# Reordering a hand-synchronised DLRM tower: start-up loads and waits, gather release, PE warm-up, and the first tile's Gram matmuls interleaved with layer 1

A Trainium2 kernel in raw Bass, reviewed for correctness before it was run.

## The reference

~~~python
import numpy as np
import jax
import jax.numpy as jnp
def _softmax(x, axis=-1):
    return jax.nn.softmax(x, axis=axis)
def _gelu(x):
    return jax.nn.gelu(x, approximate=True)
def _silu(x):
    return jax.nn.silu(x)
def _sigmoid(x):
    return jax.nn.sigmoid(x)
def _layernorm(x, axis=-1, eps=1e-05):
    m = jnp.mean(x, axis=axis, keepdims=True)
    v = jnp.var(x, axis=axis, keepdims=True)
    return (x - m) / jnp.sqrt(v + eps)
def _scatter_add(tgt, idx, src, axis=0):
    return tgt.at[idx].add(src)
def _segment_sum(src, seg, n):
    return jax.ops.segment_sum(src, seg, n)
kernel_name = 'mk_dlrm_tower_d1_rec_r8_2a03e6'
def setup_inputs(seed: int=0):
    np.random.seed(seed)
    _w = jnp.asarray
    def _rec_inputs():
        import jax
        import jax.numpy as jnp
        _tk = jax.random.key(seed)
        ids = jnp.stack([jax.random.randint(jax.random.fold_in(_tk, 200 + f), (2048,), 0, v, jnp.int32) for f, v in enumerate([1000, 1000, 125000, 1000, 12500, 1250, 1000, 12500, 1000, 1000, 1250, 1250, 1000, 1000, 1250, 1000, 1250, 1000, 1000, 1250, 1250, 12500, 1250, 1000, 12500, 1000])], axis=1)
        tbl_0 = 0.05 * jax.random.normal(jax.random.fold_in(_tk, 500 + 0), (1000, 128), jnp.float32)
        tbl_1 = 0.05 * jax.random.normal(jax.random.fold_in(_tk, 500 + 1), (1000, 128), jnp.float32)
        tbl_2 = 0.05 * jax.random.normal(jax.random.fold_in(_tk, 500 + 2), (125000, 128), jnp.float32)
        tbl_3 = 0.05 * jax.random.normal(jax.random.fold_in(_tk, 500 + 3), (1000, 128), jnp.float32)
        tbl_4 = 0.05 * jax.random.normal(jax.random.fold_in(_tk, 500 + 4), (12500, 128), jnp.float32)
        tbl_5 = 0.05 * jax.random.normal(jax.random.fold_in(_tk, 500 + 5), (1250, 128), jnp.float32)
        tbl_6 = 0.05 * jax.random.normal(jax.random.fold_in(_tk, 500 + 6), (1000, 128), jnp.float32)
        tbl_7 = 0.05 * jax.random.normal(jax.random.fold_in(_tk, 500 + 7), (12500, 128), jnp.float32)
        tbl_8 = 0.05 * jax.random.normal(jax.random.fold_in(_tk, 500 + 8), (1000, 128), jnp.float32)
        tbl_9 = 0.05 * jax.random.normal(jax.random.fold_in(_tk, 500 + 9), (1000, 128), jnp.float32)
        tbl_10 = 0.05 * jax.random.normal(jax.random.fold_in(_tk, 500 + 10), (1250, 128), jnp.float32)
        tbl_11 = 0.05 * jax.random.normal(jax.random.fold_in(_tk, 500 + 11), (1250, 128), jnp.float32)
        tbl_12 = 0.05 * jax.random.normal(jax.random.fold_in(_tk, 500 + 12), (1000, 128), jnp.float32)
        tbl_13 = 0.05 * jax.random.normal(jax.random.fold_in(_tk, 500 + 13), (1000, 128), jnp.float32)
        tbl_14 = 0.05 * jax.random.normal(jax.random.fold_in(_tk, 500 + 14), (1250, 128), jnp.float32)
        tbl_15 = 0.05 * jax.random.normal(jax.random.fold_in(_tk, 500 + 15), (1000, 128), jnp.float32)
        tbl_16 = 0.05 * jax.random.normal(jax.random.fold_in(_tk, 500 + 16), (1250, 128), jnp.float32)
        tbl_17 = 0.05 * jax.random.normal(jax.random.fold_in(_tk, 500 + 17), (1000, 128), jnp.float32)
        tbl_18 = 0.05 * jax.random.normal(jax.random.fold_in(_tk, 500 + 18), (1000, 128), jnp.float32)
        tbl_19 = 0.05 * jax.random.normal(jax.random.fold_in(_tk, 500 + 19), (1250, 128), jnp.float32)
        tbl_20 = 0.05 * jax.random.normal(jax.random.fold_in(_tk, 500 + 20), (1250, 128), jnp.float32)
        tbl_21 = 0.05 * jax.random.normal(jax.random.fold_in(_tk, 500 + 21), (12500, 128), jnp.float32)
        tbl_22 = 0.05 * jax.random.normal(jax.random.fold_in(_tk, 500 + 22), (1250, 128), jnp.float32)
        tbl_23 = 0.05 * jax.random.normal(jax.random.fold_in(_tk, 500 + 23), (1000, 128), jnp.float32)
        tbl_24 = 0.05 * jax.random.normal(jax.random.fold_in(_tk, 500 + 24), (12500, 128), jnp.float32)
        tbl_25 = 0.05 * jax.random.normal(jax.random.fold_in(_tk, 500 + 25), (1000, 128), jnp.float32)
        _rk = jax.random.fold_in(_tk, 7)
        r_dense_features = 7.22013e-05 + 1.00017 * jax.random.normal(jax.random.fold_in(_rk, 101), (2048, 128), jnp.float32)
        W_top1 = 0.0456912 * jax.random.normal(jax.random.fold_in(_tk, 801), (479, 512), jnp.float32)
        W_top2 = 0.0441942 * jax.random.normal(jax.random.fold_in(_tk, 802), (512, 256), jnp.float32)
        W_top3 = 0.0625 * jax.random.normal(jax.random.fold_in(_tk, 803), (256, 1), jnp.float32)
        b_top1 = jnp.zeros((512,), jnp.float32)
        b_top2 = jnp.zeros((256,), jnp.float32)
        return (r_dense_features, ids, tbl_0, tbl_1, tbl_2, tbl_3, tbl_4, tbl_5, tbl_6, tbl_7, tbl_8, tbl_9, tbl_10, tbl_11, tbl_12, tbl_13, tbl_14, tbl_15, tbl_16, tbl_17, tbl_18, tbl_19, tbl_20, tbl_21, tbl_22, tbl_23, tbl_24, tbl_25, W_top1, b_top1, W_top2, b_top2, W_top3)
    r_dense_features, ids, tbl_0, tbl_1, tbl_2, tbl_3, tbl_4, tbl_5, tbl_6, tbl_7, tbl_8, tbl_9, tbl_10, tbl_11, tbl_12, tbl_13, tbl_14, tbl_15, tbl_16, tbl_17, tbl_18, tbl_19, tbl_20, tbl_21, tbl_22, tbl_23, tbl_24, tbl_25, W_top1, b_top1, W_top2, b_top2, W_top3 = _rec_inputs()
    def _L0_rec_setup():
        import jax, jax.numpy as jnp
        import numpy as np
        FEATURE_NUM = 27
        key = jax.random.key(seed)
        k1, k2 = jax.random.split(key)
        B, N, D = (8192, FEATURE_NUM - 1, 128)
        dense_features = jax.random.normal(k1, (B, D), dtype=jnp.float32)
        sparse_features = jax.random.normal(k2, (B, N, D), dtype=jnp.float32)
        return {'dense_features': dense_features, 'sparse_features': sparse_features}
    _L0_rec_all = _L0_rec_setup()
    _L0_rec_in = {k: v for k, v in _L0_rec_all.items() if k in ()}
    del _L0_rec_all
    return {'r_dense_features': r_dense_features, 'ids': ids, 'tbl_0': tbl_0, 'tbl_1': tbl_1, 'tbl_2': tbl_2, 'tbl_3': tbl_3, 'tbl_4': tbl_4, 'tbl_5': tbl_5, 'tbl_6': tbl_6, 'tbl_7': tbl_7, 'tbl_8': tbl_8, 'tbl_9': tbl_9, 'tbl_10': tbl_10, 'tbl_11': tbl_11, 'tbl_12': tbl_12, 'tbl_13': tbl_13, 'tbl_14': tbl_14, 'tbl_15': tbl_15, 'tbl_16': tbl_16, 'tbl_17': tbl_17, 'tbl_18': tbl_18, 'tbl_19': tbl_19, 'tbl_20': tbl_20, 'tbl_21': tbl_21, 'tbl_22': tbl_22, 'tbl_23': tbl_23, 'tbl_24': tbl_24, 'tbl_25': tbl_25, 'W_top1': W_top1, 'b_top1': b_top1, 'W_top2': W_top2, 'b_top2': b_top2, 'W_top3': W_top3}
def reference(r_dense_features, ids, tbl_0, tbl_1, tbl_2, tbl_3, tbl_4, tbl_5, tbl_6, tbl_7, tbl_8, tbl_9, tbl_10, tbl_11, tbl_12, tbl_13, tbl_14, tbl_15, tbl_16, tbl_17, tbl_18, tbl_19, tbl_20, tbl_21, tbl_22, tbl_23, tbl_24, tbl_25, W_top1, b_top1, W_top2, b_top2, W_top3):
    import jax
    import jax.numpy as jnp
    def _L0_rec_ref(dense_features, sparse_features):
        import jax, jax.numpy as jnp
        import numpy as np
        FEATURE_NUM = 27
        combined = jnp.concatenate([dense_features[:, None, :], sparse_features], axis=1)
        interactions = jnp.einsum('bfd,bgd->bfg', combined, combined)
        iu, ju = jnp.triu_indices(FEATURE_NUM, k=1)
        return interactions[:, iu, ju]
    e = jnp.stack([tbl_0[ids[:, 0]], tbl_1[ids[:, 1]], tbl_2[ids[:, 2]], tbl_3[ids[:, 3]], tbl_4[ids[:, 4]], tbl_5[ids[:, 5]], tbl_6[ids[:, 6]], tbl_7[ids[:, 7]], tbl_8[ids[:, 8]], tbl_9[ids[:, 9]], tbl_10[ids[:, 10]], tbl_11[ids[:, 11]], tbl_12[ids[:, 12]], tbl_13[ids[:, 13]], tbl_14[ids[:, 14]], tbl_15[ids[:, 15]], tbl_16[ids[:, 16]], tbl_17[ids[:, 17]], tbl_18[ids[:, 18]], tbl_19[ids[:, 19]], tbl_20[ids[:, 20]], tbl_21[ids[:, 21]], tbl_22[ids[:, 22]], tbl_23[ids[:, 23]], tbl_24[ids[:, 24]], tbl_25[ids[:, 25]]], axis=1)
    z = _L0_rec_ref(r_dense_features, e)
    z = z.reshape(z.shape[0], -1)
    h = jnp.concatenate([z, r_dense_features], axis=1)
    h = jnp.maximum(h @ W_top1 + b_top1, 0.0)
    h = jnp.maximum(h @ W_top2 + b_top2, 0.0)
    y = h @ W_top3
    return y
_drawn_inputs = setup_inputs
def setup_inputs(seed=0):
    import zlib
    import numpy as np
    out = dict(_drawn_inputs(seed))
    spreads = {'b_top1': (0.0, 0.1), 'b_top2': (0.0, 0.1)}
    factors = {}
    for name, (base, spread) in spreads.items():
        noise = np.random.default_rng([zlib.crc32(name.encode()), seed]).standard_normal(out[name].shape)
        drawn = base * np.exp(spread * noise) if base else spread * noise
        out[name] = jnp.asarray(drawn.astype(out[name].dtype))
    for name, factor in factors.items():
        out[name] = (out[name] * factor).astype(out[name].dtype)
    return out
~~~

## The kernel before

This version passed the check below.

~~~python
import concourse.bass as bass
from concourse import mybir
from contextlib import ExitStack
NUM_HOT = 10
def dlrm_tower(nc, ids, dense, tables, ident, hot_ids, hot_tables, hot_rows, w1, b1, w2, b2, w3, out):
    fp32 = mybir.dt.float32
    fp32r = mybir.dt.float32r
    i16 = mybir.dt.int16
    i32 = mybir.dt.int32
    ALU = mybir.AluOpType
    ACT = mybir.ActivationFunctionType
    P = 128
    TILES = ids.shape[1]
    TURNS = TILES // 2
    NC = len(tables)
    NH = len(hot_tables)
    NR = NC + 1
    NF = NR + NH
    D = dense.shape[2]
    NJ = NF - 1
    HALF_K = 16
    SB = 2 * P
    HP_ROWS, HC = hot_rows.shape
    SLOTS = 4
    N1, N2 = w1.shape[1], w2.shape[1]
    C1, C2 = N1 // P, N2 // P
    PIECES, FILL = pair_pieces(NF)
    ZC = len(FILL)
    ZP = max(FILL)
    MOVED = 16 * len(PIECES)
    RELUS = C1 + C2
    GROUPS = [list(range(g, min(g + 4, NR))) for g in range(0, NR, 4)]
    NG = len(GROUPS)
    IDS_A = SLOTS
    PAIRS_HOT = NH // 2
    assert NH % 2 == 0 and NG == 5 and PAIRS_HOT == 5 and C1 == 4 and C2 == 2
    TILE0 = [("hot", 0), ("hot", 1), ("rows", 0, 0), ("hot", 2), ("rows", 0, 1), ("hot", 3), ("rows", 0, 2),
             ("hot", 4), ("rows", 0, 3), ("rows", 0, 4)]
    TILE1 = [("rows", 1, g) for g in range(NG)]
    UNITS = TILE0 + TILE1
    U = len(UNITS)
    BANKS = 3
    assert U % BANKS == 0
    STEPS = (TILE0[:9] + [("round_pairs",)] + TILE0[9:] + [("gram", 0), ("layer", "1a")] + TILE1[:1]
             + [("layer", "1b")] + TILE1[1:2] + [("dense",), ("layer", "2")] + TILE1[2:3] + [("layer", "3")]
             + TILE1[3:] + [("gram", 1)])
    ctx = ExitStack()
    with ctx:
        def sb(name, shape, dt=fp32):
            return ctx.enter_context(nc.sbuf_tensor(name, shape, dt))
        def sem(name):
            return ctx.enter_context(nc.semaphore(name))
        base = nc.sbuf_base
        lows = sb("lows", [P, NH * HC * D + (ZC + 1) * N1])
        hot_raw = lows[:, 0:NH * HC * D].rearrange("p (f c d) -> p f c d", f=NH, c=HC)
        w1_raw = lows[:, NH * HC * D:].rearrange("p (c n) -> p c n", n=N1)
        at = (base + 31) // 32 * 32
        hot_lo = nc.alloc_sbuf_tensor_at("hot_lo", [P, NH, HC, D], fp32r, offset=at)
        w1_lo = nc.alloc_sbuf_tensor_at("w1_lo", [P, ZC + 1, N1], fp32r, offset=at + NH * HC * D * 4)
        idx = sb("idx", [P, TILES, NC], i32)
        rows = [sb(f"rows{t}", [P, NR, D]) for t in range(2)]
        feats = sb("feats", [D, 2, P, NF])
        dense_hi = sb("dense_hi", [D, SB], fp32r)
        dense_lo = sb("dense_lo", [D, SB], fp32r)
        gram = sb("gram", [P, NJ * P])
        pairs = sb("pairs", [P, ZC, SB])
        pairs_hi = sb("pairs_hi", [P, ZC, SB], fp32r)
        pairs_lo = sb("pairs_lo", [P, ZC, SB], fp32r)
        h1 = sb("h1", [P, C1, SB])
        h2 = h1[:, 0:C2, :]
        ident_sb = sb("ident_sb", [P, P])
        w1_hi = sb("w1_hi", [P, ZC + 1, N1], fp32r)
        w2_sb = sb("w2_sb", [P, C1, N2])
        w3_sb = sb("w3_sb", [P, C2])
        b1_sb = sb("b1_sb", [P, C1])
        b2_sb = sb("b2_sb", [P, C2])
        hot_hi = sb("hot_hi", [P, NH, HC, D], fp32r)
        onehot = [sb(f"onehot{n}", [P, HC, SB], fp32r) for n in range(SLOTS)]
        hot_rows_sb = sb("hot_rows_sb", [P, HC])
        ids_b = sb("ids_b", [P, NH, SB], i16)
        y = gram[64:65, 0:TURNS * SB]
        psum = ctx.enter_context(nc.psum_tensor("psum", [P, 8, 512], fp32))
        FP, ROWS_P, GP, HP = (0, 1, 2), 3, (4, 5), (6, 7)
        idx_in = sem("idx_in")
        dense_in = [sem(f"dense_in{t}") for t in range(2)]
        gathered = [[sem(f"gathered{t}_{g}") for g in range(NG)] for t in range(2)]
        raw_in = [sem(f"raw_in{f}") for f in range(NH)]
        ids_in = [sem(f"ids_in{n}") for n in range(2)]
        consts_in = sem("consts_in")
        weights_in = sem("weights_in")
        raw_w1_in = sem("raw_w1_in")
        w1_rounded = sem("w1_rounded")
        w1_split = sem("w1_split")
        zeroed = sem("zeroed")
        pairs_rounded = sem("pairs_rounded")
        pairs_split = sem("pairs_split")
        dense_rounded = sem("dense_rounded")
        dense_split = sem("dense_split")
        hot_rounded = sem("hot_rounded")
        hot_split = sem("hot_split")
        row_numbers = sem("row_numbers")
        compared = sem("compared")
        hot_done = sem("hot_done")
        rows_done = sem("rows_done")
        feats_out = sem("feats_out")
        gram_done = [sem(f"gram_done{h}") for h in range(2)]
        gram_out = [sem(f"gram_out{h}") for h in range(2)]
        pairs_in = [sem(f"pairs_in{t}") for t in range(2)]
        mlp_a = sem("mlp_a")
        mlp_b = sem("mlp_b")
        relu_out = sem("relu_out")
        y_out = sem("y_out")
        stored = sem("stored")
        block = ctx.enter_context(nc.Block())
        def place(*unit):
            n = UNITS.index(unit)
            return n, FP[n % BANKS]
        def wait_feats(eng, s, *unit):
            eng.wait_ge(feats_out, U * s + place(*unit)[0] + 1)
        def wait_rows(eng, s, t, g):
            eng.wait_ge(rows_done, 2 * NG * s + NG * t + g + 1)
        def copy_gram(eng, copy, h, s, t, first):
            dst = gram[0:NJ, :].rearrange("i (j q h k) -> i j q h k", j=NJ, q=4, h=2)
            if t == 1:
                eng.wait_ge(pairs_in[0], MOVED * (s + 1))
            elif not first:
                eng.wait_ge(pairs_in[1], MOVED * s)
            eng.wait_ge(gram_done[h], 2 * s + t + 1)
            for q in range(4):
                copy(dst[:, :, q, h, :],
                     psum[32 * q:32 * q + NJ, GP[h], 0:HALF_K * NJ].rearrange(
                         "i (k j) -> i j k", j=NJ)).then_inc(gram_out[h], 1)
        def move_pairs(eng, t, pieces):
            for c, p0, n, j0, w in pieces:
                eng.dma_start(pairs[p0:p0 + n * w, c, t * P:(t + 1) * P],
                              gram[0:n, (j0 - 1) * P:(j0 - 1 + w) * P].rearrange(
                                  "i (j b) -> i j b", j=w)).then_inc(pairs_in[t], 16)
        LAST_HERE = PIECES[0::2]
        LAST_ACT = PIECES[1::2]
        @block.sync
        def _(sp):
            def load_ids(s, part):
                a, b = ((0, IDS_A), (IDS_A, NH))[part]
                if s > 0:
                    sp.wait_ge(compared, NH * (s - 1) + b)
                sp.dma_start(ids_b[:, a:b, :],
                             hot_ids[a:b, s * SB:(s + 1) * SB].rearrange("(o f) b -> o f b", o=1).to_broadcast(
                                 [P, b - a, SB])).then_inc(ids_in[part], 16)
            def load_dense(s, t):
                if s > 0:
                    wait_rows(sp, s - 1, t, 0)
                sp.dma_start(rows[t][:, 0, :], dense[2 * s + t, :, :]).then_inc(dense_in[t], 16)
            def wait_gram(s, t):
                if s == 0 and t == 0:
                    sp.wait_ge(zeroed, 1)
                elif s > 0:
                    sp.wait_ge(pairs_split, s)
                for h in range(2):
                    sp.wait_ge(gram_out[h], 4 * (2 * s + t + 1))
            def load_table(f):
                src = hot_tables[f].rearrange("(p c) d -> p c d", c=HC)
                for a, b in ((0, 112), (112, HP_ROWS)):
                    sp.dma_start(hot_raw[a:b, f, :, :], src[a:b, :, :]).then_inc(raw_in[f], 16)
            sp.dma_start(idx[:, :, :], ids).then_inc(idx_in, 16)
            sp.dma_start(hot_rows_sb[0:HP_ROWS, :], hot_rows).then_inc(consts_in, 16)
            load_table(0)
            load_ids(0, 0)
            load_table(1)
            sp.dma_start(ident_sb[:, :], ident).then_inc(consts_in, 16)
            load_dense(0, 0)
            load_table(2)
            load_table(3)
            load_ids(0, 1)
            load_dense(0, 1)
            for f in range(4, NH):
                load_table(f)
            sp.dma_start(w1_raw, w1.rearrange("(c p) n -> p c n", p=P)).then_inc(raw_w1_in, 16)
            sp.dma_start(w2_sb[:, :, :], w2.rearrange("(c p) n -> p c n", p=P)).then_inc(weights_in, 16)
            sp.dma_start(w3_sb[:, :], w3).then_inc(weights_in, 16)
            sp.dma_start(b1_sb[:, :], b1).then_inc(weights_in, 16)
            sp.dma_start(b2_sb[:, :], b2).then_inc(weights_in, 16)
            for s in range(TURNS):
                if s + 1 < TURNS:
                    load_ids(s + 1, 0)
                    load_dense(s + 1, 0)
                wait_gram(s, 0)
                move_pairs(sp, 0, PIECES)
                if s + 1 < TURNS:
                    load_ids(s + 1, 1)
                    load_dense(s + 1, 1)
                wait_gram(s, 1)
                move_pairs(sp, 1, PIECES if s + 1 < TURNS else LAST_HERE)
            sp.wait_ge(y_out, TURNS)
            sp.dma_start(out, y).then_inc(stored, 16)
            sp.wait_ge(stored, 16)
        @block.gpsimd
        def _(pool):
            pool.wait_ge(idx_in, 16)
            for s in range(TURNS):
                for t in range(2):
                    if s > 0:
                        wait_rows(pool, s - 1, t, NG - 1)
                    for g, features in enumerate(GROUPS):
                        for f in features:
                            if f > 0:
                                pool.indirect_dma_start(
                                    out=rows[t][:, f, :], out_offset=None, in_=tables[f - 1],
                                    in_offset=bass.IndirectOffsetOnAxis(ap=idx[:, 2 * s + t, f - 1:f], axis=0),
                                ).then_inc(gathered[t][g], 16)
        @block.vector
        def _(dve):
            def copy(o, x):
                return nc.vector.tensor_copy(o, x)
            def rest(f):
                dve.wait_ge(hot_rounded, f + 1)
                nc.vector.tensor_tensor(hot_lo[0:HP_ROWS, f, :, :].rearrange("p c d -> p (c d)"),
                                        hot_raw[0:HP_ROWS, f, :, :].rearrange("p c d -> p (c d)"),
                                        hot_hi[0:HP_ROWS, f, :, :].rearrange("p c d -> p (c d)").bitcast(fp32),
                                        ALU.subtract).then_inc(hot_split, 1)
            def compare(s, f, first):
                if f == 0 or f == IDS_A:
                    dve.wait_ge(ids_in[f // IDS_A], 16 * (s + 1))
                if f >= SLOTS:
                    dve.wait_ge(hot_done, NH * s + f - SLOTS + 1)
                elif not first:
                    dve.wait_ge(hot_done, NH * (s - 1) + (NH - 1 - (NH - 1 - f) % SLOTS) + 1)
                nc.vector.tensor_tensor(
                    onehot[f % SLOTS][0:HP_ROWS, :, :],
                    ids_b[0:HP_ROWS, f:f + 1, :].to_broadcast([HP_ROWS, HC, SB]),
                    psum[0:HP_ROWS, ROWS_P, 0:HC].rearrange("p (c o) -> p c o", o=1).to_broadcast(
                        [HP_ROWS, HC, SB]),
                    ALU.is_equal).then_inc(compared, 1)
            def rest_of_pairs(s):
                dve.wait_ge(pairs_rounded, s + 1)
                nc.vector.tensor_tensor(pairs_lo[0:ZP, :, :].rearrange("p c b -> p (c b)"),
                                        pairs[0:ZP, :, :].rearrange("p c b -> p (c b)"),
                                        pairs_hi[0:ZP, :, :].rearrange("p c b -> p (c b)").bitcast(fp32),
                                        ALU.subtract).then_inc(pairs_split, 1)
            def rest_of_dense(s):
                dve.wait_ge(dense_rounded, s + 1)
                nc.vector.tensor_tensor(dense_lo[:, :],
                                        feats[:, :, :, 0].rearrange("d t n -> d (t n)"),
                                        dense_hi[:, :].bitcast(fp32),
                                        ALU.subtract).then_inc(dense_split, 1)
            def turn(s, first, last):
                for f in range(SLOTS, NH):
                    if first:
                        rest(f)
                    compare(s, f, first)
                if first:
                    dve.wait_ge(w1_rounded, 1)
                    nc.vector.tensor_tensor(w1_lo[:, :, :].rearrange("p c n -> p (c n)"),
                                            w1_raw.rearrange("p c n -> p (c n)"),
                                            w1_hi[:, :, :].rearrange("p c n -> p (c n)").bitcast(fp32),
                                            ALU.subtract).then_inc(w1_split, 1)
                else:
                    rest_of_pairs(s - 1)
                if not last:
                    compare(s + 1, 0, False)
                copy_gram(dve, copy, 1, s, 0, first)
                if not last:
                    compare(s + 1, 1, False)
                    compare(s + 1, 2, False)
                rest_of_dense(s)
                if not last:
                    compare(s + 1, 3, False)
                copy_gram(dve, copy, 1, s, 1, first)
            nc.vector.memset(pairs[:, :, :], 0.0).then_inc(zeroed, 1)
            dve.wait_ge(row_numbers, 1)
            for f in range(SLOTS):
                rest(f)
                compare(0, f, True)
            turn(0, True, False)
            with dve.Fori(1, TURNS - 1) as s:
                turn(s, False, False)
            turn(TURNS - 1, False, True)
            rest_of_pairs(TURNS - 1)
        @block.scalar
        def _(act):
            def copy(o, x):
                return nc.scalar.activation(o, x, ACT.Copy)
            def round_hot(f):
                act.wait_ge(raw_in[f], 32)
                copy(hot_hi[0:HP_ROWS, f, :, :].rearrange("p c d -> p (c d)"),
                     hot_raw[0:HP_ROWS, f, :, :].rearrange("p c d -> p (c d)")).then_inc(hot_rounded, 1)
            def round_w1():
                act.wait_ge(raw_w1_in, 16)
                copy(w1_hi[:, :, :].rearrange("p c n -> p (c n)"),
                     w1_raw.rearrange("p c n -> p (c n)")).then_inc(w1_rounded, 1)
            def round_pairs(s):
                for t in range(2):
                    act.wait_ge(pairs_in[t], MOVED * (s + 1))
                copy(pairs_hi[0:ZP, :, :].rearrange("p c b -> p (c b)"),
                     pairs[0:ZP, :, :].rearrange("p c b -> p (c b)")).then_inc(pairs_rounded, 1)
            def copy_hot(s, u):
                n, bank = place("hot", u)
                act.wait_ge(hot_done, NH * s + 2 * u + 2)
                copy(feats[:, :, :, NR + 2 * u:NR + 2 * u + 2].rearrange("d t n f -> d (t n) f"),
                     psum[:, bank, :].rearrange("d (f n) -> d n f", f=2)).then_inc(feats_out, 1)
            def copy_rows(s, t, g, first):
                n, bank = place("rows", t, g)
                w = len(GROUPS[g])
                wait_rows(act, s, t, g)
                if g == 0 and not first:
                    act.wait_ge(dense_split, s)
                copy(feats[:, t, :, 4 * g:4 * g + w],
                     psum[:, bank, 0:w * P].rearrange("d (f n) -> d n f", f=w)).then_inc(feats_out, 1)
            def round_dense(s):
                for t in range(2):
                    wait_feats(act, s, "rows", t, 0)
                copy(dense_hi[:, :], feats[:, :, :, 0].rearrange("d t n -> d (t n)")).then_inc(dense_rounded, 1)
            def relu(dst, bias, bank, chunks):
                for n, c in enumerate(chunks):
                    nc.scalar.activation(dst[:, c, :], psum[:, bank, n * SB:(n + 1) * SB], ACT.Relu,
                                         bias=bias[:, c:c + 1]).then_inc(relu_out, 1)
            def layer1a(s):
                act.wait_ge(mlp_a, 2 * s + 1)
                relu(h1, b1_sb, HP[0], (0, 1))
            def layer1b(s):
                act.wait_ge(mlp_b, 2 * s + 1)
                relu(h1, b1_sb, HP[1], (2, 3))
            def layer2(s):
                act.wait_ge(mlp_a, 2 * s + 2)
                relu(h2, b2_sb, HP[0], (0, 1))
            def layer3(s):
                act.wait_ge(mlp_b, 2 * s + 2)
                copy(y[:, bass.ds(s * SB, SB)], psum[0:1, HP[1], 0:SB]).then_inc(y_out, 1)
            layers = {"1a": layer1a, "1b": layer1b, "2": layer2, "3": layer3}
            def turn(s, first):
                for kind, *n in STEPS:
                    if kind == "hot":
                        copy_hot(s, *n)
                        if first:
                            for f in (2 * n[0] + SLOTS, 2 * n[0] + SLOTS + 1):
                                if f < NH:
                                    round_hot(f)
                            if n[0] == PAIRS_HOT - 1:
                                round_w1()
                    elif kind == "rows":
                        copy_rows(s, *n, first)
                    elif kind == "gram":
                        copy_gram(act, copy, 0, s, *n, first)
                    elif kind == "dense":
                        round_dense(s)
                    elif kind == "round_pairs" and not first:
                        round_pairs(s - 1)
                    elif kind == "layer" and not first:
                        layers[n[0]](s - 1)
            act.wait_ge(consts_in, 16 * 2)
            copy(psum[0:HP_ROWS, ROWS_P, 0:HC], hot_rows_sb[0:HP_ROWS, :]).then_inc(row_numbers, 1)
            for f in range(SLOTS):
                round_hot(f)
            turn(0, True)
            act.wait_ge(weights_in, 16 * 4)
            with act.Fori(1, TURNS) as s:
                turn(s, False)
            for h in range(2):
                act.wait_ge(gram_out[h], 8 * TURNS)
            move_pairs(act, 1, LAST_ACT)
            round_pairs(TURNS - 1)
            for layer in layers.values():
                layer(TURNS - 1)
        @block.tensor
        def _(pe):
            def wait_bank(s, n):
                if not (isinstance(s, int) and U * s + n < BANKS):
                    pe.wait_ge(feats_out, U * s + n - BANKS + 1)
            def hot(s, u, first):
                n, bank = place("hot", u)
                wait_bank(s, n)
                for f in (2 * u, 2 * u + 1):
                    pe.wait_ge(compared, NH * s + f + 1)
                    if first:
                        pe.wait_ge(hot_split, f + 1)
                    for part in (hot_hi, hot_lo):
                        for c in range(HC):
                            mm = nc.tensor.matmul(psum[:, bank, (f % 2) * SB:(f % 2 + 1) * SB],
                                                  part[0:HP_ROWS, f, c, :],
                                                  onehot[f % SLOTS][0:HP_ROWS, c, :],
                                                  start=(part is hot_hi and c == 0),
                                                  stop=(part is hot_lo and c == HC - 1))
                    mm.then_inc(hot_done, 1)
            def transposes(s, t, g):
                n, bank = place("rows", t, g)
                if g == 0:
                    pe.wait_ge(dense_in[t], 16 * (s + 1))
                pe.wait_ge(gathered[t][g], 16 * sum(f > 0 for f in GROUPS[g]) * (s + 1))
                wait_bank(s, n)
                for m, f in enumerate(GROUPS[g]):
                    mm = nc.tensor.transpose(psum[:, bank, m * P:(m + 1) * P], rows[t][:, f, :], ident_sb[:, :])
                mm.then_inc(rows_done, 1)
            def grams(s, t, first):
                wait_feats(pe, s, "rows", t, NG - 1)
                for h in range(2):
                    if not (first and t == 0):
                        pe.wait_ge(gram_out[h], 4 * (2 * s + t))
                    for k in range(HALF_K):
                        for q in range(4):
                            n = 32 * q + HALF_K * h + k
                            mm = nc.tensor.matmul(psum[32 * q:32 * q + NJ, GP[h], k * NJ:(k + 1) * NJ],
                                                  feats[:, t, n, 0:NJ], feats[:, t, n, 1:NF],
                                                  start=True, stop=True)
                    mm.then_inc(gram_done[h], 1)
            def layer1(half, done):
                for c in (2 * half, 2 * half + 1):
                    o = psum[:, HP[half], (c % 2) * SB:(c % 2 + 1) * SB]
                    x = [(dense_hi[:, :], dense_lo[:, :])]
                    x += [(pairs_hi[0:FILL[z], z, :], pairs_lo[0:FILL[z], z, :]) for z in range(ZC)]
                    for n, (x_hi, x_lo) in enumerate(x):
                        z = (n - 1) % (ZC + 1)
                        rows_in = D if n == 0 else FILL[z]
                        w_hi, w_lo = (w[0:rows_in, z, c * P:(c + 1) * P] for w in (w1_hi, w1_lo))
                        nc.tensor.matmul(o, w_hi, x_hi, start=(n == 0), stop=False)
                        nc.tensor.matmul(o, w_hi, x_lo, start=False, stop=False)
                        mm = nc.tensor.matmul(o, w_lo, x_hi, start=False, stop=(n == ZC))
                mm.then_inc(done, 1)
            def layer1a(s):
                pe.wait_ge(pairs_split, s + 1)
                pe.wait_ge(dense_split, s + 1)
                pe.wait_ge(w1_split, 1)
                if not (isinstance(s, int) and s == 0):
                    pe.wait_ge(relu_out, RELUS * s)
                layer1(0, mlp_a)
            def layer1b(s):
                if not (isinstance(s, int) and s == 0):
                    pe.wait_ge(y_out, s)
                layer1(1, mlp_b)
            def layer2(s):
                pe.wait_ge(relu_out, RELUS * s + 2)
                for m in range(C2):
                    for c in range(C1):
                        if m == 0 and c > 1:
                            pe.wait_ge(relu_out, RELUS * s + c + 1)
                        mm = nc.tensor.matmul(psum[:, HP[0], m * SB:(m + 1) * SB],
                                              w2_sb[:, c, m * P:(m + 1) * P], h1[:, c, :],
                                              start=(c == 0), stop=(c == C1 - 1))
                mm.then_inc(mlp_a, 1)
            def layer3(s):
                pe.wait_ge(relu_out, RELUS * (s + 1))
                for m in range(C2):
                    mm = nc.tensor.matmul(psum[0:1, HP[1], 0:SB], w3_sb[:, m:m + 1], h2[:, m, :],
                                          start=(m == 0), stop=(m == C2 - 1))
                mm.then_inc(mlp_b, 1)
            layers = {"1a": layer1a, "1b": layer1b, "2": layer2, "3": layer3}
            def turn(s, first):
                for kind, *n in STEPS:
                    if kind == "hot":
                        hot(s, *n, first)
                    elif kind == "rows":
                        transposes(s, *n)
                    elif kind == "gram":
                        grams(s, *n, first)
                    elif kind == "layer" and not first:
                        layers[n[0]](s - 1)
            pe.wait_ge(consts_in, 16 * 2)
            turn(0, True)
            pe.wait_ge(weights_in, 16 * 4)
            with pe.Fori(1, TURNS) as s:
                turn(s, False)
            for layer in layers.values():
                layer(TURNS - 1)
def pair_pieces(nf):
    blocks, top = [], nf - 1
    while top > 0:
        w = min(3, top)
        blocks.append((top, top - w + 1, w))
        top -= w
    size = [n * w for n, _, w in blocks]
    def place(fill, at):
        if at == len(blocks):
            return []
        for c in range(len(fill)):
            if fill[c] + size[at] <= 128:
                rest = place(fill[:c] + [fill[c] + size[at]] + fill[c + 1:], at + 1)
                if rest is not None:
                    return [c] + rest
        return None
    chunks = -(-sum(size) // 128)
    while (placed := place([0] * chunks, 0)) is None:
        chunks += 1
    fill, pieces = [0] * chunks, []
    for c, (n, j0, w) in zip(placed, blocks):
        pieces.append((c, fill[c], n, j0, w))
        fill[c] += n * w
    return pieces, fill
def kernel(**inputs):
    import numpy as np
    import concourse.bacc as bacc
    from concourse.bass_utils import run_bass_kernel_spmd
    ids = np.asarray(inputs["ids"])
    dense = np.asarray(inputs["r_dense_features"])
    w1 = np.asarray(inputs["W_top1"])
    tables = [np.asarray(inputs[f"tbl_{f}"]) for f in range(ids.shape[1])]
    batch, d = dense.shape
    nf = len(tables) + 1
    hot = [f for f, x in enumerate(tables) if x.shape[0] == 1000][:NUM_HOT]
    cold = [f for f in range(len(tables)) if f not in hot]
    order = [0] + [f + 1 for f in cold + hot]
    def by_tile(a):
        return a.reshape(batch // 128, 128, -1)
    pieces, fill = pair_pieces(nf)
    rows = np.full((len(fill) + 1, 128), -1)
    row_of = {(i, j): n for n, (i, j) in enumerate(zip(*np.triu_indices(nf, 1)))}
    for c, p0, n, j0, w in pieces:
        for i in range(n):
            for j in range(j0, j0 + w):
                if i < j:
                    rows[c, p0 + w * i + j - j0] = row_of[tuple(sorted((order[i], order[j])))]
    rows[-1, :d] = len(row_of) + np.arange(d)
    padded = np.concatenate([w1, np.zeros((1, w1.shape[1]), w1.dtype)])
    arrays = {
        "ids": by_tile(ids)[:, :, cold].transpose(1, 0, 2),
        "dense": by_tile(dense),
        "ident": np.eye(128, dtype=np.float32),
        "hot_ids": np.ascontiguousarray(ids[:, hot].T).view(np.int16)[:, 0::2],
        "hot_rows": np.arange(1000, dtype=np.float32).reshape(125, 8),
        "w1": padded[rows.ravel()],
        "b1": np.asarray(inputs["b_top1"]).reshape(-1, 128).T,
        "w2": np.asarray(inputs["W_top2"]),
        "b2": np.asarray(inputs["b_top2"]).reshape(-1, 128).T,
        "w3": np.asarray(inputs["W_top3"]).reshape(-1, 128).T,
    }
    for f, x in enumerate(tables):
        arrays[f"table{f}"] = x
    arrays = {k: np.ascontiguousarray(v) for k, v in arrays.items()}
    nc = bacc.Bacc("TRN2", target_bir_lowering=False, num_devices=1, dynamic_dma_scratch_size=8192)
    ap = {k: nc.dram_tensor(k, v.shape, mybir.dt.from_np(v.dtype), kind="ExternalInput").ap()
          for k, v in arrays.items()}
    out = nc.dram_tensor("out", (1, batch), mybir.dt.float32, kind="ExternalOutput").ap()
    dlrm_tower(nc, ap["ids"], ap["dense"], [ap[f"table{f}"] for f in cold], ap["ident"], ap["hot_ids"],
               [ap[f"table{f}"] for f in hot], ap["hot_rows"],
               ap["w1"], ap["b1"], ap["w2"], ap["b2"], ap["w3"], out)
    r = run_bass_kernel_spmd(nc, [arrays], core_ids=[0])
    return r.results[0]["out"].reshape(batch, 1)
~~~

## The change

The change shortens start-up and keeps the tensor engine busy. Constant loads get their own semaphores, compares run ahead of the table splits, hot matmuls wait for only the half of the table they read, and 32 dummy transposes warm the PE. Gathers for the next turn start as soon as their own feature group has been transposed. In steady turns, the first tile's Gram matmuls are cut into eight pieces per half and placed between the layer 1 matmuls of the previous turn, and hot and row units alternate.

~~~diff
--- before.py
+++ after.py
@@ -18,8 +18,9 @@
     NF = NR + NH
     D = dense.shape[2]
     NJ = NF - 1
     HALF_K = 16
+    WARM = 32
     SB = 2 * P
     HP_ROWS, HC = hot_rows.shape
     SLOTS = 4
     N1, N2 = w1.shape[1], w2.shape[1]
@@ -31,20 +32,20 @@
     RELUS = C1 + C2
     GROUPS = [list(range(g, min(g + 4, NR))) for g in range(0, NR, 4)]
     NG = len(GROUPS)
     IDS_A = SLOTS
-    PAIRS_HOT = NH // 2
-    assert NH % 2 == 0 and NG == 5 and PAIRS_HOT == 5 and C1 == 4 and C2 == 2
-    TILE0 = [("hot", 0), ("hot", 1), ("rows", 0, 0), ("hot", 2), ("rows", 0, 1), ("hot", 3), ("rows", 0, 2),
-             ("hot", 4), ("rows", 0, 3), ("rows", 0, 4)]
+    HOT = [list(range(f, min(f + 2, NH))) for f in range(0, NH, 2)]
+    assert NG == 5 and len(HOT) == 5 and C1 == 4 and C2 == 2
+    TILE0 = [("hot", 0), ("rows", 0, 0), ("hot", 1), ("rows", 0, 1), ("hot", 2), ("rows", 0, 2), ("hot", 3),
+             ("rows", 0, 3), ("rows", 0, 4), ("hot", 4)]
     TILE1 = [("rows", 1, g) for g in range(NG)]
     UNITS = TILE0 + TILE1
     U = len(UNITS)
     BANKS = 3
     assert U % BANKS == 0
-    STEPS = (TILE0[:9] + [("round_pairs",)] + TILE0[9:] + [("gram", 0), ("layer", "1a")] + TILE1[:1]
-             + [("layer", "1b")] + TILE1[1:2] + [("dense",), ("layer", "2")] + TILE1[2:3] + [("layer", "3")]
-             + TILE1[3:] + [("gram", 1)])
+    STEPS = (TILE0[:7] + [("round_pairs",)] + TILE0[7:] + TILE1[:1] + [("both", "1a")] + TILE1[1:2]
+             + [("both", "1b")] + TILE1[2:3] + [("dense",), ("layer", "2")] + TILE1[3:]
+             + [("layer", "3"), ("gram", 1)])
     ctx = ExitStack()
     with ctx:
         def sb(name, shape, dt=fp32):
             return ctx.enter_context(nc.sbuf_tensor(name, shape, dt))
@@ -85,9 +86,10 @@
         dense_in = [sem(f"dense_in{t}") for t in range(2)]
         gathered = [[sem(f"gathered{t}_{g}") for g in range(NG)] for t in range(2)]
         raw_in = [sem(f"raw_in{f}") for f in range(NH)]
         ids_in = [sem(f"ids_in{n}") for n in range(2)]
-        consts_in = sem("consts_in")
+        hot_rows_in = sem("hot_rows_in")
+        ident_in = sem("ident_in")
         weights_in = sem("weights_in")
         raw_w1_in = sem("raw_w1_in")
         w1_rounded = sem("w1_rounded")
         w1_split = sem("w1_split")
@@ -160,20 +162,21 @@
             def load_table(f):
                 src = hot_tables[f].rearrange("(p c) d -> p c d", c=HC)
                 for a, b in ((0, 112), (112, HP_ROWS)):
                     sp.dma_start(hot_raw[a:b, f, :, :], src[a:b, :, :]).then_inc(raw_in[f], 16)
+            sp.dma_start(hot_rows_sb[0:HP_ROWS, :], hot_rows).then_inc(hot_rows_in, 16)
             sp.dma_start(idx[:, :, :], ids).then_inc(idx_in, 16)
-            sp.dma_start(hot_rows_sb[0:HP_ROWS, :], hot_rows).then_inc(consts_in, 16)
+            sp.dma_start(ident_sb[:, :], ident).then_inc(ident_in, 16)
+            load_ids(0, 0)
             load_table(0)
-            load_ids(0, 0)
             load_table(1)
-            sp.dma_start(ident_sb[:, :], ident).then_inc(consts_in, 16)
+            load_table(2)
             load_dense(0, 0)
-            load_table(2)
             load_table(3)
             load_ids(0, 1)
+            load_table(4)
             load_dense(0, 1)
-            for f in range(4, NH):
+            for f in range(5, NH):
                 load_table(f)
             sp.dma_start(w1_raw, w1.rearrange("(c p) n -> p c n", p=P)).then_inc(raw_w1_in, 16)
             sp.dma_start(w2_sb[:, :, :], w2.rearrange("(c p) n -> p c n", p=P)).then_inc(weights_in, 16)
             sp.dma_start(w3_sb[:, :], w3).then_inc(weights_in, 16)
@@ -197,11 +200,11 @@
         def _(pool):
             pool.wait_ge(idx_in, 16)
             for s in range(TURNS):
                 for t in range(2):
-                    if s > 0:
-                        wait_rows(pool, s - 1, t, NG - 1)
                     for g, features in enumerate(GROUPS):
+                        if s > 0:
+                            wait_rows(pool, s - 1, t, g)
                         for f in features:
                             if f > 0:
                                 pool.indirect_dma_start(
                                     out=rows[t][:, f, :], out_offset=None, in_=tables[f - 1],
@@ -243,11 +246,11 @@
                                         dense_hi[:, :].bitcast(fp32),
                                         ALU.subtract).then_inc(dense_split, 1)
             def turn(s, first, last):
                 for f in range(SLOTS, NH):
+                    compare(s, f, first)
                     if first:
                         rest(f)
-                    compare(s, f, first)
                 if first:
                     dve.wait_ge(w1_rounded, 1)
                     nc.vector.tensor_tensor(w1_lo[:, :, :].rearrange("p c n -> p (c n)"),
                                             w1_raw.rearrange("p c n -> p (c n)"),
@@ -267,10 +270,10 @@
                 copy_gram(dve, copy, 1, s, 1, first)
             nc.vector.memset(pairs[:, :, :], 0.0).then_inc(zeroed, 1)
             dve.wait_ge(row_numbers, 1)
             for f in range(SLOTS):
+                compare(0, f, True)
                 rest(f)
-                compare(0, f, True)
             turn(0, True, False)
             with dve.Fori(1, TURNS - 1) as s:
                 turn(s, False, False)
             turn(TURNS - 1, False, True)
@@ -293,11 +296,12 @@
                 copy(pairs_hi[0:ZP, :, :].rearrange("p c b -> p (c b)"),
                      pairs[0:ZP, :, :].rearrange("p c b -> p (c b)")).then_inc(pairs_rounded, 1)
             def copy_hot(s, u):
                 n, bank = place("hot", u)
-                act.wait_ge(hot_done, NH * s + 2 * u + 2)
-                copy(feats[:, :, :, NR + 2 * u:NR + 2 * u + 2].rearrange("d t n f -> d (t n) f"),
-                     psum[:, bank, :].rearrange("d (f n) -> d n f", f=2)).then_inc(feats_out, 1)
+                a, w = HOT[u][0], len(HOT[u])
+                act.wait_ge(hot_done, NH * s + a + w)
+                copy(feats[:, :, :, NR + a:NR + a + w].rearrange("d t n f -> d (t n) f"),
+                     psum[:, bank, 0:w * SB].rearrange("d (f n) -> d n f", f=w)).then_inc(feats_out, 1)
             def copy_rows(s, t, g, first):
                 n, bank = place("rows", t, g)
                 w = len(GROUPS[g])
                 wait_rows(act, s, t, g)
@@ -333,9 +337,9 @@
                         if first:
                             for f in (2 * n[0] + SLOTS, 2 * n[0] + SLOTS + 1):
                                 if f < NH:
                                     round_hot(f)
-                            if n[0] == PAIRS_HOT - 1:
+                            if n[0] == len(HOT) - 1:
                                 round_w1()
                     elif kind == "rows":
                         copy_rows(s, *n, first)
                     elif kind == "gram":
@@ -343,11 +347,14 @@
                     elif kind == "dense":
                         round_dense(s)
                     elif kind == "round_pairs" and not first:
                         round_pairs(s - 1)
-                    elif kind == "layer" and not first:
-                        layers[n[0]](s - 1)
-            act.wait_ge(consts_in, 16 * 2)
+                    elif kind in ("layer", "both"):
+                        if not first:
+                            layers[n[0]](s - 1)
+                        if n[0] == "1a":
+                            copy_gram(act, copy, 0, s, 0, first)
+            act.wait_ge(hot_rows_in, 16)
             copy(psum[0:HP_ROWS, ROWS_P, 0:HC], hot_rows_sb[0:HP_ROWS, :]).then_inc(row_numbers, 1)
             for f in range(SLOTS):
                 round_hot(f)
             turn(0, True)
@@ -367,13 +374,13 @@
                     pe.wait_ge(feats_out, U * s + n - BANKS + 1)
             def hot(s, u, first):
                 n, bank = place("hot", u)
                 wait_bank(s, n)
-                for f in (2 * u, 2 * u + 1):
+                for f in HOT[u]:
                     pe.wait_ge(compared, NH * s + f + 1)
-                    if first:
-                        pe.wait_ge(hot_split, f + 1)
                     for part in (hot_hi, hot_lo):
+                        if first:
+                            pe.wait_ge(hot_rounded if part is hot_hi else hot_split, f + 1)
                         for c in range(HC):
                             mm = nc.tensor.matmul(psum[:, bank, (f % 2) * SB:(f % 2 + 1) * SB],
                                                   part[0:HP_ROWS, f, c, :],
                                                   onehot[f % SLOTS][0:HP_ROWS, c, :],
@@ -388,21 +395,31 @@
                 wait_bank(s, n)
                 for m, f in enumerate(GROUPS[g]):
                     mm = nc.tensor.transpose(psum[:, bank, m * P:(m + 1) * P], rows[t][:, f, :], ident_sb[:, :])
                 mm.then_inc(rows_done, 1)
+            def wait_gram_out(s, t, h, first):
+                if not (first and t == 0):
+                    pe.wait_ge(gram_out[h], 4 * (2 * s + t))
+            def gram_piece(t, h, k0, k1):
+                for k in range(k0, k1):
+                    for q in range(4):
+                        n = 32 * q + HALF_K * h + k
+                        mm = nc.tensor.matmul(psum[32 * q:32 * q + NJ, GP[h], k * NJ:(k + 1) * NJ],
+                                              feats[:, t, n, 0:NJ], feats[:, t, n, 1:NF],
+                                              start=True, stop=True)
+                if k1 == HALF_K:
+                    mm.then_inc(gram_done[h], 1)
             def grams(s, t, first):
                 wait_feats(pe, s, "rows", t, NG - 1)
                 for h in range(2):
-                    if not (first and t == 0):
-                        pe.wait_ge(gram_out[h], 4 * (2 * s + t))
-                    for k in range(HALF_K):
-                        for q in range(4):
-                            n = 32 * q + HALF_K * h + k
-                            mm = nc.tensor.matmul(psum[32 * q:32 * q + NJ, GP[h], k * NJ:(k + 1) * NJ],
-                                                  feats[:, t, n, 0:NJ], feats[:, t, n, 1:NF],
-                                                  start=True, stop=True)
-                    mm.then_inc(gram_done[h], 1)
-            def layer1(half, done):
+                    wait_gram_out(s, t, h, first)
+                    gram_piece(t, h, 0, HALF_K)
+            def gram0_wait(s, h, first):
+                if h == 0:
+                    wait_feats(pe, s, *(TILE0[-1]))
+                wait_gram_out(s, 0, h, first)
+            def layer1(half, done, gram_s=None):
+                pieces = 0
                 for c in (2 * half, 2 * half + 1):
                     o = psum[:, HP[half], (c % 2) * SB:(c % 2 + 1) * SB]
                     x = [(dense_hi[:, :], dense_lo[:, :])]
                     x += [(pairs_hi[0:FILL[z], z, :], pairs_lo[0:FILL[z], z, :]) for z in range(ZC)]
@@ -412,20 +429,26 @@
                         w_hi, w_lo = (w[0:rows_in, z, c * P:(c + 1) * P] for w in (w1_hi, w1_lo))
                         nc.tensor.matmul(o, w_hi, x_hi, start=(n == 0), stop=False)
                         nc.tensor.matmul(o, w_hi, x_lo, start=False, stop=False)
                         mm = nc.tensor.matmul(o, w_lo, x_hi, start=False, stop=(n == ZC))
-                mm.then_inc(done, 1)
-            def layer1a(s):
+                        if n == ZC and c % 2 == 1:
+                            mm.then_inc(done, 1)
+                        if gram_s is not None:
+                            if pieces == 0:
+                                gram0_wait(gram_s, half, False)
+                            gram_piece(0, half, 2 * pieces, 2 * pieces + 2)
+                            pieces += 1
+            def layer1a(s, gram_s=None):
                 pe.wait_ge(pairs_split, s + 1)
                 pe.wait_ge(dense_split, s + 1)
                 pe.wait_ge(w1_split, 1)
                 if not (isinstance(s, int) and s == 0):
                     pe.wait_ge(relu_out, RELUS * s)
-                layer1(0, mlp_a)
-            def layer1b(s):
+                layer1(0, mlp_a, gram_s)
+            def layer1b(s, gram_s=None):
                 if not (isinstance(s, int) and s == 0):
                     pe.wait_ge(y_out, s)
-                layer1(1, mlp_b)
+                layer1(1, mlp_b, gram_s)
             def layer2(s):
                 pe.wait_ge(relu_out, RELUS * s + 2)
                 for m in range(C2):
                     for c in range(C1):
@@ -451,9 +474,17 @@
                     elif kind == "gram":
                         grams(s, *n, first)
                     elif kind == "layer" and not first:
                         layers[n[0]](s - 1)
-            pe.wait_ge(consts_in, 16 * 2)
+                    elif kind == "both" and first:
+                        half = ("1a", "1b").index(n[0])
+                        gram0_wait(s, half, first)
+                        gram_piece(0, half, 0, HALF_K)
+                    elif kind == "both":
+                        layers[n[0]](s - 1, s)
+            pe.wait_ge(ident_in, 16)
+            for n in range(WARM):
+                nc.tensor.transpose(psum[:, HP[0], 0:P], ident_sb[:, :], ident_sb[:, :])
             turn(0, True)
             pe.wait_ge(weights_in, 16 * 4)
             with pe.Fori(1, TURNS) as s:
                 turn(s, False)
~~~

## The check

The check is the build for the chip, then a run in the instruction-level simulator with its race detector on. The run must end, and the outputs must be finite and agree with the reference within bounds. The ways it can end:

A. it passes
B. a data race: two accesses to the same memory (SBUF, PSUM or DRAM) that nothing orders, a PSUM bank conflict among them
C. a semaphore race: a wait that different increments can meet, or an increment or clear that is not ordered with a wait and can change what the wait sees
D. deadlock or hang: instructions wait on each other for ever, whether the build finds the cycle, the simulator stops, or the run times out
E. NaN or inf turns up in an output or on the way
F. wrong values: finite, but they differ from the reference by more than the check allows
G. a read of memory that was never written or still holds another tile's data, or an access out of bounds
H. the build refuses the kernel: no space, an operand or instruction that the hardware rules do not allow, or a check of the builder such as low-precision accumulation
I. the chip stops the program with an error

## The review, before the run

Real sizes: TURNS=8, NH=10, NR=17, NF=27, U=15, BANKS=3.

**Gram pieces inside `layer1`.** This is the place that deserves the least trust. `gram_piece(0, half, 2 * pieces, 2 * pieces + 2)` covers k=0..15 only if the loop body runs exactly eight times, so ZC must be 3.
- The pair blocks have sizes 78, 69, 60, 51, 42, 33, 24, 15 and 4, which sum to 376.
- They fit three chunks: 78+42+4, 69+33+24 and 60+51+15. The backtracking search therefore succeeds at three.
- Two values of c times four values of n gives eight pieces. The last has `k1 == HALF_K` and raises `gram_done[h]` once.
- `mm.then_inc(done, 1)` fires at n==ZC on the odd c, which is the last layer 1 matmul.
- Gram writes banks 4/5 and layer 1 writes 6/7. A gram `start=True` therefore cannot clear written-bits of the open layer 1 group.

**Gram inputs.** `gram0_wait` waits for `TILE0[-1]`, now `("hot", 4)` at n=9, so `feats_out >= 15s+10`. ACT copies units in the same order, so all of tile 0 is present. Half 1 follows in PE order. Later ACT copies in the turn write only `feats` t=1. The next turn's `copy_hot` waits on `hot_done`, raised by PE after `("gram", 1)`.

**Gram outputs.** PE waits `gram_out[h] >= 8s` for t=0 and `8s+4` for t=1. ACT now copies h=0, t=0 after the 1a relu. DVE still copies h=1. The `pairs_in` guards on the SBUF `gram` buffer are unchanged.

**Layer buffers.** `round_dense(s)` follows the 1b relu on ACT, which waited for `mlp_b`, so PE has finished reading `dense_hi/lo`. `round_pairs` has the same protection from the previous turn. HP bank reuse still waits on `relu_out` and `y_out`.

**Deadlock, steady turn.**
- ACT stops at `round_pairs(s-1)` after hot 3. Its DMAs need only results of turn s-1.
- DVE's `compare(s,9)` needs `hot_done` 10s+6, which is hot 2.
- `compare(s+1,0)` needs 10s+9, in hot 4. PE reaches hot 4 with `feats_out >= 15s+7`, copied before `round_pairs`.
- PE layer 1a then needs `pairs_split >= s`, which DVE raises before `compare(s+1,0)`. No cycle.

**Deadlock, turn 0.** `compare(0,f)` for f≥4 needs `hot_done >= f-3`, while `rest(f)` needs `hot_rounded >= f+1`. ACT rounds 4/5 after hot 0, 6/7 after hot 1 and 8/9 after hot 2. Those pairs need only splits that DVE has already made. `round_w1` follows hot 4, after all ten splits.

**Gathers.** Pool waits `wait_rows(pool, s - 1, t, g)` before rewriting that group. PE raises `rows_done` after the group's last transpose, itself after `gathered[t][g]` was waited on. The slices are disjoint, and increments of two turns cannot mix. At most two tiles of gathers are outstanding, as before.

**Hot tables.** `hot_hi` is read after `hot_rounded >= f+1`, and `hot_lo` after `hot_split >= f+1`. The in-place split still waits for the rounding.

**Start-up.** ACT reads `hot_rows_sb` after `hot_rows_in` 16. PE reads `ident_sb` after `ident_in` 16. Each semaphore has one DMA, and every table load still gives `raw_in[f]` its 32.

**Warm-up.** The 32 transposes write bank 6 (`HP[0]`). No other engine touches it before layer 1a of turn 0, which runs in turn 1 on PE and opens with `start=True`. The repeated writes are same-engine; the Trainium skill's PSUM page says matmuls complete in program order. The operands are initialised fp32.

**FP banks.** `wait_bank` uses the new unit index n against `feats_out`, counted in that same order. 15 is divisible by 3, so banks stay aligned across turns.

**Numerics.** Each sum keeps its operands and accumulation order.

Chances: A 0.91, B 0.03, C 0.01, D 0.02, E 0.005, F 0.01, G 0.005, H 0.01, I 0.00.

Forecast: A.

## The result

The version passed the check. It also gave the right result on a Trainium2 chip.

## Why

The check with its race detector passed, and a Trainium2 chip gave the right result. No run leaves one of these waits out, so each failure described below is read from the code and not run.

**Inputs of the first tile's Gram.** The new `TILE0` ends with `("hot", 4)` at index 9, and `("rows", 0, 4)` is now at index 8. `gram0_wait` calls `wait_feats(pe, s, *(TILE0[-1]))`, so PE waits for `feats_out >= 15s + 10`. ACT raises `feats_out` in unit order, so all 27 features of that tile are then in `feats`.

The old form, `wait_feats(pe, s, "rows", t, NG - 1)`, was enough for t=0 only while that unit came last. Kept for t=0 here, it would wait for 15s + 9 and leave the copy of hot pair 4 unordered with the matmuls. The `wait_bank` before `("rows", 1, 0)` needs only 15s + 8, so it would not cover the gap.

**Number of Gram pieces.** `gram_piece(0, half, 2 * pieces, 2 * pieces + 2)` runs once per `(c, n)`. The pair blocks fill three chunks, so ZC is 3 and the body runs 2 × 4 = 8 times. That gives k = 0 to 15, and `if k1 == HALF_K` raises `gram_done` once per half.

No assertion ties ZC to HALF_K. With ZC = 2 the last k1 would be 12 and these pieces would not raise `gram_done`. With ZC = 4 the output columns would pass 512.

**Completion of layer 1.** `if n == ZC and c % 2 == 1: mm.then_inc(done, 1)` fires once per half, on the last layer 1 matmul. Without the test on c, `mlp_a` and `mlp_b` would run ahead, and ACT could read a bank whose second column group was unfinished. ACT's later wait on `mlp_b` also keeps `round_dense(s)` and the next `round_pairs` off operands still being read, as do its later waits on `rows_done`.

**Open accumulation groups.** Gram matmuls with `start=True` now fall between matmuls of an open layer 1 group. By the Trainium skill's PSUM page, such a matmul clears written-bits over its whole bank on the quadrants it touches. Gram uses `GP = (4, 5)` and layer 1 uses `HP = (6, 7)`, so no partial sum is lost. On a chip, a shared bank would have given wrong sums.

**Gathers.** Pool waits with `wait_rows(pool, s - 1, t, g)` before it refills a group. PE raises that count on the group's last transpose, after its own wait on `gathered[t][g]`. So the old rows have been read, and increments of two turns cannot mix.

**Hot tables.** `hot_hi` is read after `hot_rounded >= f + 1` and `hot_lo` after `hot_split >= f + 1`, each in front of its own half. DVE now compares before it splits. In turn 0, `compare(0, f)` for f ≥ 4 needs `hot_done >= f - 3`, which rests on splits earlier in DVE's order, so no cycle closes.

**Start-up.** The old `consts_in` covered two DMAs, and ACT and PE each waited for 32. Each DMA now has its own semaphore and a wait for 16. Waiting for 16 on the shared one could have been met by the wrong DMA.

**Not settled.** Nothing shown says whether the new order or the 32 transposes save time.

## On a chip

The check says nothing of speed, and the chip's right result does not show that the 32 warm-up transposes raise the PE clock. This rests on a skill page: the tensor-engine page of the Trainium skill says that transpose mode does not count as PE-busy in the way matmuls do.

## The review in hindsight

The forecast was right. The deciding step was "`gram0_wait` waits for `TILE0[-1]`, now `("hot", 4)` at n=9": it followed the reordered unit list into the one wait whose old form would have become too weak. The second was the count of pair chunks, "ZC must be 3", which shows that the eight pieces cover k = 0 to 15 exactly.

The remaining steps hold as well: separate banks for Gram and layer 1, `rows_done` ordering the refills, and the turn 0 chain of compares, splits and roundings.

One small gap: the review found that the code depends on ZC = 3 but did not say that no assertion guards it. That does not touch the result for these shapes.

## What to carry to other kernels

When a list of units is reordered, find each wait that names "the last unit" and work out its count again from the new order. When work is cut into pieces inside another loop, multiply out that loop's trips and check that the pieces cover the whole range and that the completion increment fires exactly once. When matmuls with `start=True` are placed inside an open accumulation group, check that they lie in another PSUM bank or touch only other quadrants of its bank.
